# A change to a kernel

A Trainium2 kernel in Tile. Each change is traced through the code before it is run; then its result is given, and at the end why.

## The kernel

This version passes the check below.

~~~python
import math
from contextlib import ExitStack
import concourse.bass as bass
import concourse.tile as tile
from concourse import mybir
from concourse.bass import ts
from concourse.masks import make_identity
from concourse._compat import with_exitstack
F32 = mybir.dt.float32
BF16 = mybir.dt.bfloat16
I32 = mybir.dt.int32
U8 = mybir.dt.uint8
AF = mybir.ActivationFunctionType
ALU = mybir.AluOpType
AX = mybir.AxisListType
PSUM = bass.MemoryType.PSUM
P = 128
FMAX = 3.4028234663852886e38
MAGIC = 12582912.0
LN_EPS = 1e-5
LAG = 30.0
RMS_EPS = 1e-8
QUANT_EPS = 1e-5
@with_exitstack
def layer(
    ctx: ExitStack,
    tc: tile.TileContext,
    x: bass.AP,
    latent_ctx: bass.AP,
    mask: bass.AP,
    ln_x_g: bass.AP,
    ln_x_b: bass.AP,
    ln_l_g: bass.AP,
    ln_l_b: bass.AP,
    q_gamma: bass.AP,
    k_gamma: bass.AP,
    w_q: bass.AP,
    w_kv: bass.AP,
    w_out: bass.AP,
    b_out: bass.AP,
    w1: bass.AP,
    conv_w: bass.AP,
    conv_b: bass.AP,
    w2: bass.AP,
    out: bass.AP,
    behind: bass.AP | None,
):
    nc = tc.nc
    _, NL, D = x.shape
    NX = latent_ctx.shape[1]
    DH = q_gamma.shape[0]
    H = D // DH
    NPAIR = H * DH // P
    ND = D // P
    HID = w1.shape[0]
    NH = HID // P
    NQB = NL // P
    G = 256
    QPG = G // P
    NG = NL // G
    QW = 512
    NU = NL // QW
    NSUB = QW // P
    assert QW == 512 and NSUB * D == NPAIR * QW
    assert D == 256 and NPAIR == 2 and NL % 512 == 0
    x_t = x.rearrange("o (n p) d -> p (o n) d", p=P)
    out_t = out.rearrange("o (n p) d -> p (o n) d", p=P)
    NCB = (NX + P - 1) // P
    NLB = NL // P
    NKB = NCB + NLB
    NK = NKB * P
    const = ctx.enter_context(tc.tile_pool(name="const", bufs=1))
    sm = ctx.enter_context(tc.tile_pool(name="sm", bufs=4))
    ident = const.tile([P, P], F32, name="ident")
    make_identity(nc, ident)
    ident16 = const.tile([P, P], BF16, name="ident16")
    nc.vector.tensor_copy(ident16, ident)
    ones = const.tile([P, P], F32, name="ones")
    nc.gpsimd.memset(ones, 1.0)
    ones16 = const.tile([P, P], BF16, name="ones16")
    nc.vector.memset(ones16, 1.0)
    neg_half = const.tile([P, 2 * H], F32, name="neg_half")
    nc.gpsimd.memset(neg_half, -0.5)
    def inverse_root(x, floor, op, rows, shape, gpsimd=nc.gpsimd):
        gpsimd.tensor_scalar(x, x, floor, None, op)
        e = neg_half[:rows, : shape[-1]] if len(shape) == 1 else neg_half[
            :rows, : shape[0] * shape[1]
        ].rearrange("p (a b) -> p a b", a=shape[0])
        gpsimd.tensor_tensor(x, x, e, ALU.pow)
    wo_sb = const.tile([P, ND, D], F32, name="wo_sb")
    bo_sb = const.tile([P, D], F32, name="bo_sb")
    w1T = const.tile([P, ND, HID], BF16, name="w1T")
    w2T = const.tile([P, NH, D], BF16, name="w2T")
    cw_sb = const.tile([P, NH, 3], F32, name="cw_sb")
    cb_sb = const.tile([P, NH], F32, name="cb_sb")
    w_mean = const.tile([P, 2], F32, name="w_mean")
    maskc = const.tile([P, NCB], F32, name="maskc")
    OFF = 1
    xq_all = const.tile([P, ND, NL + 2 * OFF], BF16, name="xq_all")
    units1 = const.tile([P, NQB], F32, name="units1")
    for edge in (OFF - 1, OFF + NL):
        nc.gpsimd.memset(xq_all[:, :, edge : edge + 1], 0.0)
    q_un = [const.tile([P, NPAIR * QW], F32, name=f"q_un{g}") for g in range(NU)]
    qT = [t.rearrange("p (j q) -> p j q", j=NPAIR) for t in q_un]
    x1 = [q_un[qb // NSUB].rearrange("p (s d) -> p s d", d=D)[:, qb % NSUB, :] for qb in range(NQB)]
    NC = QW // 32
    sel = const.tile([P, NC], F32, name="sel")
    nc.vector.tensor_copy(sel, ident[:, 0:NC])
    for base in (32, 80, 112):
        nc.vector.tensor_tensor(sel, sel, ident[:, base : base + NC], ALU.add)
    second = const.tile([P, 1], F32, name="second")
    nc.vector.memset(second, 0.0)
    for base in (32, 96):
        nc.vector.memset(second[base : base + 32, :], -1.0)
    att = ExitStack()
    keys = att.enter_context(tc.tile_pool(name="keys", bufs=1))
    kT = keys.tile([P, NPAIR, NK], F32, name="kT")
    v_sb = keys.tile([P, NKB, D], F32, name="v_sb")
    if NX % P:
        nc.gpsimd.memset(kT[:, :, NX : NCB * P], 0.0)
        nc.gpsimd.memset(v_sb[:, NCB - 1, :], 0.0)
    mxp = att.enter_context(tc.tile_pool(name="mxp", bufs=1 if behind is None else 2))
    ps_1 = ctx.enter_context(tc.tile_pool(name="ps_1", bufs=1, space=PSUM))
    loop_ps = ExitStack()
    ps_b = loop_ps.enter_context(tc.tile_pool(name="ps_b", bufs=3, space=PSUM))
    ps_o = loop_ps.enter_context(tc.tile_pool(name="ps_o", bufs=1, space=PSUM))
    def big(name):
        return ps_b.tile([P, 2, 512], F32, tag="big", name=name)
    def bank(name, shape, dtype=F32):
        return ps_1.tile(shape, dtype, tag="bank", name=name)
    def halves(hh):
        return slice(hh * DH, (hh + 1) * DH)
    class InOrder:
        def __init__(self, engine):
            self.engine = engine
        def __getattr__(self, name):
            def call(*args, **kwargs):
                return tc.keep_in_program_order(getattr(self.engine, name)(*args, **kwargs))
            return call
    tensor, vector = InOrder(nc.tensor), InOrder(nc.vector)
    scalar, gpsimd = InOrder(nc.scalar), InOrder(nc.gpsimd)
    units = [(g, pr) for g in range(NU) for pr in range(NPAIR)]
    looked = [NCB] if behind is not None else [*range(NCB, NKB), *range(NCB)]
    NLK = len(looked)
    mxs = {}
    if behind is not None:
        near = const.tile([P, len(units)], F32, name="near")
    def raw_scores(u, j, st, start=True):
        g, pr = units[u]
        for hh in range(2):
            tensor.matmul(
                st[:, hh, :], kT[halves(hh), pr, ts(j, P)], qT[g][halves(hh), pr, :],
                start=start, stop=True,
            )
    def look(u, n):
        j = looked[n]
        st = big("sa")
        raw_scores(u, j, st)
        if behind is not None:
            mxs[u] = mxp.tile([P, 1], F32, tag="mxs", name="mxs")
            vector.tensor_reduce(
                mxs[u], st.rearrange("p h q -> p (h q)"), AX.X, ALU.max
            )
            return
        if n == 0:
            mxs[u] = mxp.tile([P, 2, NC, NLK], F32, tag="mxs", name="mxs")
        if j < NCB:
            sg = mxp.tile([P, 2, QW], F32, tag="sg", name="sg")
            scalar.activation(
                sg, st, AF.Identity, bias=maskc[:, j : j + 1]
            )
            st = sg
        vector.tensor_reduce(
            mxs[u][:, :, :, n], st.rearrange("p h (c i) -> p h c i", i=32), AX.X, ALU.max,
            apply_transpose=True,
        )
    shifts = {}
    beats = [*range(NCB, NCB + 4), *range(NCB), *range(NCB + 4, NKB)]
    beats = [beats[i : i + 3] for i in range(0, NKB, 3)]
    first_beat = beats[0]
    def column_maxima(u):
        if behind is not None:
            m = sm.tile([P, P], F32, tag="m4", name="m4", bufs=2)
            vector.tensor_copy(m, mxs.pop(u).to_broadcast([P, P]))
            return m
        m1 = sm.tile([P, 2 * NC], F32, tag="m1", name="m1", bufs=2)
        vector.tensor_reduce(
            m1, mxs.pop(u).rearrange("p h c j -> p (h c) j"), AX.X, ALU.max
        )
        m4 = sm.tile([P, 4, 2 * NC], F32, tag="m4", name="m4", bufs=2)
        vector.tensor_copy(m4, m1.unsqueeze(1).to_broadcast([P, 4, 2 * NC]))
        return m4
    def transpose_maxima(m4):
        tp = bank("tpm", [P, 2, P])
        tensor.transpose(
            tp[:, 0, :], m4 if behind is not None else m4.rearrange("p a b -> p (a b)"), ident
        )
        return tp
    def row_maxima(tp):
        if behind is not None:
            nm = sm.tile([P, 1], F32, tag="nm", name="nm", bufs=2)
            vector.tensor_reduce(nm, tp[:, 0, :], AX.X, ALU.max, negate=True)
            return tp, nm, None
        nm = sm.tile([P, 32], F32, tag="nm", name="nm", bufs=2)
        hi = sm.tile([P, 32], BF16, tag="hi", name="hi", bufs=2)
        for dst in (hi, nm):
            vector.tensor_reduce(
                dst, tp[:, 0, :].rearrange("p (a i) -> p i a", a=4), AX.X, ALU.max,
                negate=True,
            )
        return tp, nm, hi
    def place_maxima(u, tp, nm, hi):
        if behind is not None:
            bias = sm.tile([P, NCB + 1], F32, tag="bias", name="bias", bufs=2)
            vector.tensor_scalar(bias[:, :NCB], maskc, nm, None, ALU.add)
            vector.tensor_copy(bias[:, NCB:], nm)
            shifts[u] = bias
            return
        val = tp[:, 1, :32]
        vector.scalar_tensor_tensor(val, hi, second, nm, ALU.mult, ALU.add)
        rows = sm.tile([P, NC, 32], BF16, tag="rows", name="rows", bufs=2)
        vector.tensor_tensor(
            rows, val.unsqueeze(1).to_broadcast([P, NC, 32]),
            sel.unsqueeze(2).to_broadcast([P, NC, 32]), ALU.mult,
        )
        shifts[u] = rows.rearrange("p c i -> p (c i)")
    with tc.tile_pool(name="pro", bufs=1, side="right") as pro, tc.tile_pool(
        name="pw", bufs=2, side="right"
    ) as pw:
        groups = [(True, a, 4, P) for a in range(0, NL, 512)]
        for a in range(0, NX, 512):
            n = min(512, NX - a)
            groups.append((False, a, n // P, P) if n >= P else (False, a, 1, n))
        order = [0] + list(range(NL // 512, len(groups))) + list(range(1, NL // 512))
        groups = [groups[i] for i in order]
        toks = {}
        def load(i):
            latent, t0, nb, rows = groups[i]
            t = pw.tile([P, 4, D], F32, tag="tok", name="tok", bufs=8)
            if latent:
                nc.sync.dma_start(t, x_t[:, t0 // P : t0 // P + 4, :])
            else:
                nc.sync.dma_start(
                    t[:rows, :nb, :],
                    latent_ctx[0, t0 : t0 + nb * rows, :].rearrange("(b p) d -> p b d", p=rows),
                )
            toks[i] = t
        load(0)
        load(1)
        def column(name, src, engine):
            t = pro.tile([P, ND], F32, name=name)
            engine.dma_start(t, src.rearrange("(c p) -> p c", p=P))
            return t
        def head_column(name, src):
            t = pro.tile([P, 1], F32, name=name)
            for i in range(P // DH):
                nc.sync.dma_start(t[i * DH : (i + 1) * DH, :], src.rearrange("(d o) -> d o", o=1))
            return t
        lg, lb = column("lg", ln_l_g, nc.scalar), column("lb", ln_l_b, nc.scalar)
        wq_sb = pro.tile([P, ND, D], F32, name="wq_sb")
        nc.scalar.dma_start(wq_sb, w_q.rearrange("(c p) o -> p c o", p=P))
        wkv_sb = pro.tile([P, ND, 2 * D], F32, name="wkv_sb")
        nc.scalar.dma_start(wkv_sb, w_kv.rearrange("(c p) o -> p c o", p=P))
        qg, kg = head_column("qg", q_gamma), head_column("kg", k_gamma)
        xg, xb = column("xg", ln_x_g, nc.sync), column("xb", ln_x_b, nc.sync)
        mask8c = pro.tile([P, NCB], U8, name="mask8c")
        nc.gpsimd.memset(mask8c, 0)
        def load_rest():
            for n in range(2, len(groups)):
                load(n)
            full = NX // P
            nc.sync.dma_start(
                mask8c[:, :full], mask[0, : full * P].rearrange("(j p) -> p j", p=P)
            )
            if NX % P:
                nc.sync.dma_start(
                    mask8c[: NX % P, full : full + 1],
                    mask[0, full * P :].rearrange("(p o) -> p o", o=1),
                )
            fetch_weights()
            nc.sync.dma_start(wo_sb, w_out.rearrange("(c p) o -> p c o", p=P))
            nc.sync.dma_start(bo_sb, b_out.rearrange("(o d) -> o d", o=1).to_broadcast([P, D]))
            nc.sync.dma_start(cw_sb, conv_w.rearrange("(c p) o k -> p c (o k)", p=P))
            nc.sync.dma_start(cb_sb, conv_b.rearrange("(c p) -> p c", p=P))
        moments = {}
        def measure(i):
            latent, _, nb, rows = groups[i]
            t = toks[i]
            st = pw.tile([P, 4, 6], F32, tag="st", name="st")
            mv = pw.tile([P, 4, 2], F32, tag="mv", name="mv", bufs=3)
            rs = pw.tile([P, 4], F32, tag="rs", name="rs", bufs=3)
            for b in range(nb):
                vector.bn_stats(st[:rows, b, :], t[:rows, b, :])
            for b in range(nb):
                vector.bn_aggr(mv[:rows, b, :], st[:rows, b, :])
            r, v = rs[:rows, :nb], mv[:rows, :nb, 1]
            if latent:
                vector.tensor_scalar(r, v, 1.0 + LN_EPS, None, ALU.mult)
                inverse_root(r, LN_EPS * LN_EPS, ALU.add, rows, (nb,), gpsimd)
            else:
                vector.tensor_copy(r, v)
                inverse_root(r, LN_EPS, ALU.add, rows, (nb,), gpsimd)
            moments[i] = mv, rs
        def normalize(i):
            _, _, nb, rows = groups[i]
            t = toks[i]
            mv, rs = moments.pop(i)
            for b in range(nb):
                vector.tensor_scalar(
                    t[:rows, b, :], t[:rows, b, :], mv[:rows, b, 0:1], rs[:rows, b : b + 1],
                    ALU.subtract, ALU.mult,
                )
        feats = {}
        def to_features(i):
            latent, _, nb, rows = groups[i]
            g, b_ = (lg, lb) if latent else (xg, xb)
            n = nb * rows
            t = toks.pop(i)
            feats[i] = pw.tile([P, ND, 512], F32, tag="feat", name="feat")
            tp = big("tp")
            for c in range(ND):
                for b in range(nb):
                    tensor.transpose(
                        tp[:, c, b * rows : (b + 1) * rows], t[:rows, b, ts(c, P)],
                        ident[:rows, :rows],
                    )
            for c in range(ND):
                scalar.activation(
                    feats[i][:, c, :n], tp[:, c, :n], AF.Identity,
                    bias=b_[:, c : c + 1], scale=g[:, c : c + 1],
                )
        to_scale, to_place = [], []
        def head_norm(src, nb, rows, gamma, dst):
            raw = pw.tile([P, 2, D], F32, tag="raw", name="raw", bufs=4)
            sq = pw.tile([P, 2, D], F32, tag="sq", name="sq")
            ss = pw.tile([P, 2, H], F32, tag="ss", name="ss", bufs=4)
            scalar.activation(sq[:rows, :nb, :], src, AF.Square, scale=DH ** -0.5)
            scalar.copy(raw[:rows, :nb, :], src)
            vector.tensor_reduce(
                ss[:rows, :nb, :], sq[:rows, :nb, :].rearrange("p b (h d) -> p b h d", d=DH),
                AX.X, ALU.add,
            )
            s = ss[:rows, :nb, :]
            inverse_root(s, RMS_EPS * RMS_EPS, ALU.max, rows, (nb, H), gpsimd)
            def scale():
                raw_h = raw[:rows, :nb, :].rearrange("p b (h d) -> p b h d", d=DH)
                vector.tensor_tensor(
                    raw_h, raw_h, s.unsqueeze(3).to_broadcast([rows, nb, H, DH]), ALU.mult
                )
            def place():
                tp = ps_o.tile([P, NPAIR, 2 * P], F32, tag="ot", name="tph")
                for b in range(nb):
                    for j in range(NPAIR):
                        tensor.transpose(
                            tp[:, j, b * rows : (b + 1) * rows], raw[:rows, b, ts(j, P)],
                            ident[:rows, :rows],
                        )
                scalar.activation(dst, tp[:, :, : nb * rows], AF.Copy, scale=gamma)
            to_scale.append(scale)
            to_place.append(place)
        def project_kv(j, nb, rows, feat, c0):
            kv = big("kv")
            for b in range(nb):
                for c in range(ND):
                    tensor.matmul(
                        kv[:rows, b, :], feat[:, c, c0 + b * rows : c0 + (b + 1) * rows],
                        wkv_sb[:, c, :], start=(c == 0), stop=(c == ND - 1),
                    )
            head_norm(
                kv[:rows, :nb, :D], nb, rows, kg, kT[:, :, j * P : j * P + nb * rows]
            )
            scalar.copy(v_sb[:rows, j : j + nb, :], kv[:rows, :nb, D:])
        def project_q(qb, feat, c0):
            qp = big("qp")[:, :, :D]
            for b in range(2):
                for c in range(ND):
                    tensor.matmul(
                        qp[:, b, :], feat[:, c, c0 + b * P : c0 + (b + 1) * P], wq_sb[:, c, :],
                        start=(c == 0), stop=(c == ND - 1),
                    )
            g, s = divmod(qb, NSUB)
            head_norm(qp, 2, P, qg, qT[g][:, :, s * P : (s + 2) * P])
        def parts(i):
            latent, t0, nb, rows = groups[i]
            feat = feats.pop(i)
            for b in range(0, nb, 2):
                if latent:
                    yield lambda b=b: project_q(t0 // P + b, feat, b * P)
                n = min(2, nb - b)
                j = t0 // P + b + (NCB if latent else 0)
                yield lambda j=j, n=n, b=b: project_kv(j, n, rows, feat, b * P)
        w_parts = [[], []]
        def fetch_weights():
            for i, w in enumerate((w1, w2)):
                src = w.rearrange("(k a p) d -> p k a d", p=P, k=2)
                for k in range(2):
                    t = pro.tile([P, 4 * D], F32, name=f"w_sb{i}{k}")
                    nc.sync.dma_start(t.rearrange("p (a d) -> p a d", d=w.shape[1]), src[:, k])
                    w_parts[i].append(t)
        def weight_steps(i):
            part = pro.tile([P, 2], F32, name=f"part{i}")
            wr = pro.tile([P, 1], F32, name=f"wr{i}")
            wi = pro.tile([P, NH * D], BF16, name=f"wi{i}")
            wm = w_mean[:, i : i + 1]
            for k, f in enumerate(w_parts[i]):
                vector.tensor_reduce(
                    part[:, k : k + 1], f, AX.X, ALU.add, apply_absolute_value=True
                )
            yield
            tot = bank("tot", [P, 1])
            for k in range(2):
                tensor.matmul(tot, ones, part[:, k : k + 1], start=(k == 0), stop=(k == 1))
            vector.tensor_scalar(wm, tot, 1.0 / (D * HID), QUANT_EPS, ALU.mult, ALU.max)
            vector.reciprocal(wr, wm)
            yield
            for k, f in enumerate(w_parts[i]):
                vector.tensor_scalar(f, f, wr, MAGIC, ALU.mult, ALU.add)
                vector.tensor_scalar(f, f, MAGIC + 1.0, MAGIC - 1.0, ALU.min, ALU.max)
                vector.tensor_scalar(wi[:, ts(k, 4 * D)], f, -MAGIC, None, ALU.add)
                yield
            w3 = wi.rearrange("p (a d) -> p a d", d=(w1, w2)[i].shape[1])
            for k in range(ND):
                tp = big("tpw")[:, 0, :].bitcast(BF16).rearrange("p (n r) -> p n r", n=NH)
                for n in range(NH):
                    tensor.transpose(
                        tp[:, n, :], w3[:, n, ts(k, P)] if i == 0 else w3[:, k, ts(n, P)], ident16
                    )
                if i == 0:
                    vector.tensor_copy(w1T[:, k, :], tp.rearrange("p n r -> p (n r)"))
                else:
                    vector.tensor_copy(w2T[:, :, ts(k, P)], tp)
                yield
        weight_work = [step for i in range(2) for step in [weight_steps(i)] * 6]
        maxima_work = []
        if NLK == 1:
            box = {}
            maxima_work += [
                lambda: look(0, 0), lambda: box.update(m=column_maxima(0)),
                lambda: box.update(m=transpose_maxima(box["m"])),
                lambda: place_maxima(0, *row_maxima(box["m"])),
            ]
        measure(0)
        normalize(0)
        to_features(0)
        measure(1)
        load_rest()
        for i in range(len(groups)):
            pieces = list(parts(i))
            for n, part in enumerate(pieces):
                part()
                if len(to_scale) > 1:
                    to_scale.pop(0)()
                if (i, n) == (0, 0):
                    vector.tensor_scalar(qg, qg, DH ** -0.5, None, ALU.mult)
                    normalize(1)
                elif i and weight_work:
                    next(weight_work.pop(0))
                if n == (i == 0):
                    if i + 1 < len(groups):
                        to_features(i + 1)
                    if i + 2 < len(groups):
                        measure(i + 2)
                if len(to_place) > 2:
                    to_place.pop(0)()
                if (i, n) == (2, 0):
                    vector.tensor_scalar(maskc, mask8c, FMAX, -FMAX, ALU.mult, ALU.add)
                if i > 1 and maxima_work:
                    maxima_work.pop(0)()
                if n == len(pieces) - 1 and i + 2 < len(groups):
                    normalize(i + 2)
        early = []
        while to_scale:
            to_scale.pop(0)()
        for step in weight_work:
            next(step)
        if NLK == 1:
            for j in first_beat:
                st = big("st")
                raw_scores(0, j, st)
                early.append(st)
                if len(early) > 1 and to_place:
                    to_place.pop(0)()
        while to_place:
            to_place.pop(0)()
        if NLK > 1:
            for n in range(NLK):
                look(0, n)
            place_maxima(0, *row_maxima(transpose_maxima(column_maxima(0))))
    plan = {}
    FRONT, MID, END, LATE = range(4)
    def at(k, call, when):
        plan.setdefault((k, when), []).append(call)
    def quant_scales(amax, n, vector=nc.vector):
        vector.tensor_scalar(amax, amax, QUANT_EPS, None, ALU.max)
        sc = sm.tile([P, QPG], F32, tag="qsc", name="qsc")
        vector.reciprocal(sc[:, :n], amax)
        vector.tensor_scalar(sc[:, :n], sc[:, :n], 127.0, None, ALU.mult)
        return sc
    def product_units(amax, i):
        vector.tensor_scalar(amax, amax, w_mean[:, i : i + 1], 1.0 / 127.0, ALU.mult, ALU.mult)
    def as_rows(cols, n):
        cm = sm.tile([P, QPG, P], F32, tag="cm", name="cm", bufs=2)
        for i in range(n):
            gpsimd.tensor_scalar(cm[:, i, :], ones, cols[:, i : i + 1], None, ALU.mult)
        return cm
    def repeat_rows(tp, cm):
        for i in range(QPG):
            tensor.transpose(tp[:, i, :], cm[:, i, :], ident)
    wk = ctx.enter_context(tc.tile_pool(name="wk", bufs=1, side="right"))
    ptp = ctx.enter_context(tc.tile_pool(name="ptp", bufs=6, side="right"))
    acp = ctx.enter_context(tc.tile_pool(name="acp", bufs=2, side="right"))
    with att:
        def scores(u, j):
            st = big("st")
            if behind is not None:
                raw_scores(u, j, st)
                return st
            rows = shifts[u]
            for hh in range(2):
                tensor.matmul(
                    st[:, hh, :], ones16[halves(hh), :], rows[halves(hh), :],
                    start=True, stop=False,
                )
            raw_scores(u, j, st, start=False)
            return st
        def exponential(u, j, st):
            pt = ptp.tile([P, 2, QW], F32, tag="pt", name="pt")
            if behind is not None:
                i = min(j, NCB)
                bias = shifts[u][:, i : i + 1]
            else:
                bias = maskc[:, j : j + 1] if j < NCB else 0.0
            scalar.activation(pt, st, AF.Exp, bias=bias)
            return pt
        def attend(u, j, pt, ot, first, last):
            g, pr = units[u]
            for hh in range(2):
                h = 2 * pr + hh
                tensor.matmul(
                    ot[halves(hh), :], v_sb[:, j, h * DH : (h + 1) * DH], pt[:, hh, :],
                    start=first, stop=last,
                )
        def add_dma(dst, src, first):
            if first:
                gpsimd.dma_start(dst, src)
            else:
                gpsimd.dma_start(dst, src, accum_op=ALU.add)
        def add_up(u, b, n, pt, sums):
            acc, acd, acv = sums
            if (n == 0 or (n == 1 and b % 2)) and (u < len(units) - 1 or b < NB - 3):
                i = 3 * (b // 2) + b % 2 + n
                add_dma(sums[i % 2], pt, i < 2)
            elif b == 0 and n == 1:
                vector.tensor_copy(acv, pt)
            else:
                vector.tensor_tensor(acv, acv, pt, ALU.add)
        def finish_unit(k, u, sums, dst):
            box = {}
            acc, acd, acv = sums
            end = u == len(units) - 1
            def join(part):
                vector.tensor_tensor(acv, acv, part, ALU.add)
            def denominators():
                box["dn"] = bank("dn", [P, QW])
                sum_rows(box["dn"], [acv])
            def divide():
                box["r"] = wk.tile([P, QW], F32, tag="r", name="r")
                vector.reciprocal(box["r"], box["dn"])
                vector.tensor_tensor(dst, dst, box["r"], ALU.mult)
            at(k - 2 if end else k + 1, lambda: join(acc), FRONT)
            at(k - 1 if end else k + 2, lambda: join(acd), FRONT)
            if not end:
                at(k + 2, denominators, MID)
                at(k + 2, divide, END)
                at(k + 3, lambda: compare(u, box["r"]), END)
        def sum_rows(dn, terms):
            for n, term in enumerate(terms):
                for hh in range(2):
                    tensor.matmul(
                        dn[halves(hh), :], ones[:, :DH], term[:, hh, :],
                        start=(n == 0), stop=(n == len(terms) - 1),
                    )
        def compare(u, r):
            if behind is None:
                return
            within = wk.tile([P, QW], BF16, tag="within", name="within")
            vector.tensor_scalar(within, r, math.exp(LAG), None, ALU.is_le)
            vector.scalar_tensor_tensor(within, r, math.exp(-LAG), within, ALU.is_ge, ALU.mult)
            vector.tensor_reduce(near[:, u : u + 1], within, AX.X, ALU.min)
        def block_steps(qb, oT, sub, po):
            box = {}
            def project_out():
                box["po"] = po()
                for c in range(ND):
                    tensor.matmul(
                        box["po"], oT[:, c, ts(sub, P)], wo_sb[:, c, :],
                        start=(c == 0), stop=(c == ND - 1),
                    )
            def residual():
                vector.tensor_tensor(x1[qb], box["po"], x1[qb], ALU.add)
                st = sm.tile([P, 6], F32, tag="st3", name="st3")
                box["mv"] = sm.tile([P, 2], F32, tag="mv3", name="mv3")
                vector.bn_stats(st, x1[qb])
                vector.bn_aggr(box["mv"], st)
            def inverse_deviation():
                inverse_root(box["mv"][:, 1:2], LN_EPS, ALU.add, P, (1,), gpsimd)
            def normalize():
                box["y"] = wk.tile([P, D], F32, tag="y", name="y")
                vector.tensor_scalar(
                    box["y"], x1[qb], box["mv"][:, 0:1], box["mv"][:, 1:2], ALU.subtract, ALU.mult
                )
                vector.tensor_reduce(
                    units1[:, qb : qb + 1], box["y"], AX.X, ALU.max, apply_absolute_value=True
                )
                box["sc"] = quant_scales(units1[:, qb : qb + 1], 1, vector)
            def quantize():
                vector.tensor_scalar(box["y"], box["y"], box["sc"][:, 0:1], None, ALU.mult)
                box["yq"] = wk.tile([P, D], BF16, tag="yq", name="yq", bufs=2)
                vector.tensor_scalar(box["yq"], box["y"], MAGIC, -MAGIC, ALU.add, ALU.add)
            def transpose():
                t0 = OFF + qb * P
                tp = bank("tpy", [P, 2, P])
                yT = tp[:, 0, :].bitcast(BF16).rearrange("p (c t) -> p c t", c=ND)
                for c in range(ND):
                    tensor.transpose(yT[:, c, :], box["yq"][:, ts(c, P)], ident16)
                tensor.transpose(tp[:, 1, :], box["cm"][:, 0, :], ident)
                scalar.copy(xq_all[:, :, t0 : t0 + P], yT)
                scalar.copy(ib_all[:, 1 + qb * P : 1 + (qb + 1) * P], tp[:, 1, :])
            def bias():
                gpsimd.tensor_tensor(x1[qb], x1[qb], bo_sb, ALU.add)
            def unit_row():
                product_units(units1[:, qb : qb + 1], 0)
                box["cm"] = as_rows(units1[:, qb : qb + 1], 1)
            return (
                bias, project_out, residual, inverse_deviation, normalize, quantize, unit_row,
                transpose,
            )
        def finish_block(k, *args):
            steps = block_steps(*args, lambda: bank("po", [P, D]))
            for n, call in zip((-1, 0, 0, 1, 2, 2, 2, 3), steps):
                at(k + n, call, MID if call is steps[1] else END)
        fp = att.enter_context(tc.tile_pool(name="fp", bufs=1 if behind is None else 2))
        ib_all = fp.tile([P, NL + 2], F32, name="ib_all", bufs=1)
        for edge in (0, NL + 1):
            nc.gpsimd.memset(ib_all[:, edge : edge + 1], 0.0)
        NP = NH // 2
        NC2 = NH // 2
        groups_ = [{} for _ in range(NG)]
        chunk = {}
        where = {
            "ph": big, "py": lambda: big("py")[:, 0, :D],
            "t": lambda: fp.tile([P, G, NC2], F32, tag="t", name="t", bufs=3),
        }
        def hidden(s):
            g, c = s // NP, s % NP * 2
            ph = where["ph"]("ph")
            for j in range(2):
                for k in range(ND):
                    tensor.matmul(
                        ph[:, j, : G + 2], w1T[:, k, ts(c + j, P)],
                        xq_all[:, k, OFF - 1 + g * G : OFF + 1 + g * G + G], start=(k == 0), stop=(k == ND - 1),
                    )
            chunk[s] = {"ph": ph}
        def dequantize(s):
            t0 = s // NP * G
            h = fp.tile([P, 2, G + 2], F32, tag="h", name="h", bufs=2)
            vector.tensor_tensor(
                h, chunk[s]["ph"][:, :, : G + 2],
                ib_all[:, t0 : t0 + G + 2].unsqueeze(1).to_broadcast([P, 2, G + 2]), ALU.mult,
            )
            chunk[s]["h"] = h
        def taps(s):
            c = s % NP * 2
            h = chunk[s]["h"]
            pre = fp.tile([P, 2, G], F32, tag="pre", name="pre", bufs=3)
            side = fp.tile([P, 3, G], F32, tag="side", name="side")
            chunk[s].update(pre=pre, side=side)
            for n, j, tap in ((1, 1, 0), (2, 1, 2), (0, 0, 0)):
                scalar.activation(
                    side[:, n, :], h[:, j, tap : G + tap], AF.Copy,
                    scale=cw_sb[:, c + j, tap : tap + 1],
                )
            for j in range(2):
                vector.tensor_scalar(
                    pre[:, j, :], h[:, j, 1 : G + 1], cw_sb[:, c + j, 1:2], cb_sb[:, c + j : c + j + 1],
                    ALU.mult, ALU.add,
                )
        def last_tap(s):
            c = s % NP * 2
            h, pre, side = chunk[s]["h"], chunk[s]["pre"], chunk[s]["side"]
            gpsimd.tensor_tensor(side[:, 1, :], side[:, 1, :], side[:, 2, :], ALU.add)
            vector.scalar_tensor_tensor(
                pre[:, 0, :], h[:, 0, 2 : G + 2], cw_sb[:, c, 2:3], pre[:, 0, :], ALU.mult, ALU.add
            )
            gpsimd.tensor_tensor(pre, pre, side[:, 0:2, :], ALU.add)
        def silu(s):
            g, c = s // NP, s % NP * 2
            if c % NC2 == 0:
                groups_[g].setdefault("t", []).append(where["t"]())
            t = groups_[g]["t"][-1][:, :, c % NC2 : c % NC2 + 2]
            scalar.activation(t.rearrange("p t c -> p c t"), chunk.pop(s)["pre"], AF.Silu)
        def diagonals(n):
            t = acp.tile([P, 2, QW], F32, tag="ac", name="dg", bufs=3).rearrange("p h q -> p (h q)")
            for i in range(6):
                c, tap = 4 * n + 2 * (i // 3), i % 3
                gpsimd.tensor_scalar(t[:, ts(i, P)], ident, cw_sb[:, c, tap : tap + 1], None, ALU.mult)
                chunk[c, tap] = t[:, ts(i, P)]
        def end_taps(s):
            c = s % NP * 2
            h = chunk[s]["h"]
            pre = fp.tile([P, 2, G], F32, tag="pre", name="pre", bufs=3)
            side = fp.tile([P, 3, G], F32, tag="side", name="side")
            chunk[s].update(pre=pre, side=side)
            scalar.activation(
                pre[:, 1, :], h[:, 1, 1 : G + 1], AF.Identity,
                bias=cb_sb[:, c + 1 : c + 2], scale=cw_sb[:, c + 1, 1:2],
            )
            scalar.activation(side[:, 1, :], h[:, 1, 0:G], AF.Copy, scale=cw_sb[:, c + 1, 0:1])
        def end_convolve(s):
            c = s % NP * 2
            for tap in range(3):
                tensor.matmul(
                    chunk[s]["ph"][:, 0, :G], chunk[c, tap], chunk[s]["h"][:, 0, tap : G + tap],
                    start=(tap == 0), stop=(tap == 2),
                )
        def end_last_tap(s):
            c = s % NP * 2
            h, pre, side = chunk[s]["h"], chunk[s]["pre"], chunk[s]["side"]
            vector.scalar_tensor_tensor(
                pre[:, 1, :], h[:, 1, 2 : G + 2], cw_sb[:, c + 1, 2:3], pre[:, 1, :],
                ALU.mult, ALU.add,
            )
            gpsimd.tensor_tensor(pre[:, 1, :], pre[:, 1, :], side[:, 1, :], ALU.add)
        def end_silu(s, j):
            g, c = s // NP, s % NP * 2
            if c % NC2 == 0 and j == 0:
                groups_[g].setdefault("t", []).append(where["t"]())
            t = groups_[g]["t"][c // NC2][:, :, c % NC2 + j]
            if j == 0:
                scalar.activation(t, chunk[s]["ph"][:, 0, :G], AF.Silu, bias=cb_sb[:, c : c + 1])
            else:
                scalar.activation(t, chunk.pop(s)["pre"][:, 1, :], AF.Silu)
        def magnitudes(g, i):
            b = groups_[g]
            m = fp.tile([P, G], F32, tag="m", name="m", bufs=2)
            vector.tensor_reduce(m, b["t"][i], AX.X, ALU.max, apply_absolute_value=True)
            if i:
                vector.tensor_tensor(m, m, b["m"], ALU.max)
            b["m"] = m
        def columns(g):
            b = groups_[g]
            b["tp"] = bank("tpa", [P, QPG, P])
            for i in range(QPG):
                tensor.transpose(b["tp"][:, i, :], b["m"][:, ts(i, P)], ident)
        def scales(g):
            b = groups_[g]
            b["unit"] = sm.tile([P, QPG], F32, tag="am2", name="am2")
            vector.tensor_reduce(b["unit"], b.pop("tp"), AX.X, ALU.max)
            sc = quant_scales(b["unit"], QPG, vector)
            b["cm"] = as_rows(sc, QPG)
            product_units(b["unit"], 1)
        def scales_spread(g):
            tb = bank("tpb", [P, QPG, P])
            repeat_rows(tb, groups_[g].pop("cm"))
            groups_[g]["tb"] = fp.tile([P, G], F32, tag="tb", name="tb")
            scalar.copy(groups_[g]["tb"], tb.rearrange("p i t -> p (i t)"))
        def rounding(g, i):
            b = groups_[g]
            t = b["t"][i]
            vector.tensor_tensor(
                t, t, b["tb"].unsqueeze(2).to_broadcast([P, G, NC2]), ALU.mult
            )
            if i == 0:
                b["hq"] = fp.tile([P, G, NH], BF16, tag="hq", name="hq", bufs=1)
            vector.tensor_scalar(b["hq"][:, :, ts(i, NC2)], t, MAGIC, -MAGIC, ALU.add, ALU.add)
        def product(g, i):
            b = groups_[g]
            py = where["py"]()
            for c in range(NH):
                tensor.matmul(
                    py, b["hq"][:, ts(i, P), c], w2T[:, c, :], start=(c == 0), stop=(c == NH - 1)
                )
            qb = g * QPG + i
            res = fp.tile([P, D], F32, tag="res", name="res")
            vector.scalar_tensor_tensor(
                res, py, b["unit"][:, i : i + 1], x1[qb], ALU.mult, ALU.add
            )
            nc.sync.dma_start(out_t[:, qb, :], res)
        def feed_forward(g, k, slots, pace=2):
            for n in range(slots):
                s, t = g * NP + n, k + n * pace
                for m, call in (
                    (-1, hidden), (-1, dequantize), (0, taps), (1, last_tap), (3, silu),
                ):
                    at(t + m, lambda call=call, s=s: call(s), LATE)
                if n % 2:
                    at(t + 4, lambda n=n: magnitudes(g, n // 2), LATE)
            if slots < NP:
                return
            t = k + NP * pace
            for m, call in (
                (3, columns), (3, scales), (4, scales_spread), (4, lambda g: rounding(g, 0)),
                (5, lambda g: rounding(g, 1)), (6, lambda g: product(g, 0)),
                (6, lambda g: product(g, 1)),
            ):
                at(t + m, lambda call=call: call(g), LATE)
        NB = len(beats)
        AHEAD = NB - 4 if NLK > 1 else 1
        pts = {}
        def unit_beat(k):
            u, b = divmod(k, NB)
            return (u, b, beats[b]) if u < len(units) else (u, b, [])
        for j in beats[0]:
            pts[0, j] = exponential(0, j, early.pop(0) if early else scores(0, j))
        for g, k in enumerate((30, 48, 56, 68)):
            feed_forward(g, k, NP)
        feed_forward(4, 76, 1)
        at(NB * len(units) - 6, lambda: diagonals(0), LATE)
        at(NB * len(units) - 2, lambda: diagonals(1), LATE)
        oT = mx = ot = sums = None
        for k in range(len(units) * NB):
            u, b, blocks = unit_beat(k)
            v, _, following = unit_beat(k + 1)
            g, pr = units[u]
            ahead = u + 1 < len(units)
            if b == 0:
                if pr == 0:
                    oT = wk.tile([P, NPAIR, QW], F32, tag="oT", name="oT", bufs=2)
                ot = ps_o.tile([P, QW], F32, tag="ot", name="ot")
                sums = [
                    acp.tile([P, 2, QW], F32, tag=t[:2], name=t, bufs=b_)
                    for t, b_ in (("acc", 3), ("acd", 3), ("vec", 2))
                ]
                finish_unit(k + NB, u, sums, oT[:, pr, :])
            if b == NB - 1 and pr == NPAIR - 1:
                nc.sync.dma_start(
                    q_un[g].rearrange("p (s d) -> p s d", d=D), x_t[:, ts(g, NSUB), :]
                )
            for call in plan.pop((k, FRONT), []):
                call()
            for n, j in enumerate(blocks):
                if ahead or b < NB - 1:
                    add_up(u, b, n, pts[u, j], sums)
            last_pts = [pts[u, j] for j in blocks]
            for j in following:
                pts[v, j] = exponential(v, j, scores(v, j))
            if ahead:
                for n in range(NLK):
                    if n * AHEAD // NLK == b:
                        look(u + 1, n)
                if b == AHEAD:
                    mx = column_maxima(u + 1)
            if ahead and b == AHEAD + 2:
                mx = transpose_maxima(mx)
                place_maxima(u + 1, *row_maxima(mx))
            for call in plan.pop((k, MID), []):
                call()
            for n, j in enumerate(blocks):
                attend(u, j, pts.pop((u, j)), ot, (b, n) == (0, 0), (b, n) == (NB - 1, len(blocks) - 1))
            if b == NB - 1:
                vector.tensor_copy(oT[:, pr, :], ot)
            for call in plan.pop((k, END), []):
                call()
            if b == NB - 1 and pr == NPAIR - 1 and ahead:
                for sub in range(NSUB):
                    finish_block(k + 5 + sub, g * NSUB + sub, oT, sub)
            for call in plan.pop((k, LATE), []):
                call()
        loop_ps.close()
        ps_h = att.enter_context(tc.tile_pool(name="ps_h", bufs=2, space=PSUM))
        ps_y = att.enter_context(tc.tile_pool(name="ps_y", bufs=3, space=PSUM))
        def y_bank(name):
            return ps_y.tile([P, QW], F32, tag="y", name=name)
        where.update(
            ph=lambda name: ps_h.tile([P, 2, 512], F32, tag="ph", name=name),
            py=lambda: y_bank("py")[:, :D],
            t=lambda: ptp.tile([P, 2, QW], F32, tag="pt", name="t").rearrange(
                "p h q -> p (h q)"
            ).rearrange("p (t c) -> p t c", c=NC2),
        )
        BIAS, PO, RESIDUAL, INVERSE, NORM, QUANT, ROW, TURN = range(8)
        dn = y_bank("dn")
        r = wk.tile([P, QW], F32, tag="r", name="r")
        sum_rows(dn, [*last_pts, sums[2]])
        def divide_part(sub):
            part = oT[:, NPAIR - 1, ts(sub, P)]
            vector.reciprocal(r[:, ts(sub, P)], dn[:, ts(sub, P)])
            vector.tensor_tensor(part, part, r[:, ts(sub, P)], ALU.mult)
        pos = {}
        def po(sub):
            if sub % 2 == 0:
                pos[sub // 2] = y_bank("po")
            return pos[sub // 2][:, ts(sub % 2, D)]
        steps = [
            block_steps(NQB - NSUB + sub, oT, sub, lambda sub=sub: po(sub)) for sub in range(NSUB)
        ]
        def run(sub, *names):
            for n in names:
                steps[sub][n]()
        def head(i):
            if i == 0:
                for sub in range(2):
                    divide_part(sub)
                    run(sub, PO)
                run(0, RESIDUAL, INVERSE)
            if i in (1, 2):
                divide_part(i + 1)
                run(i + 1, PO)
            if 1 <= i <= NSUB:
                run(i - 1, NORM, QUANT, ROW)
                if i < NSUB:
                    run(i, RESIDUAL, INVERSE)
        rest = [call for key in sorted(plan) for call in plan.pop(key)]
        slots = list(range(4 * NP + 1, NG * NP))
        N = len(slots)
        def tick(i):
            if 0 <= i - 2 < N:
                end_silu(slots[i - 2], 1)
            if 0 <= i - 1 < N:
                end_silu(slots[i - 1], 0)
            if i < N:
                dequantize(slots[i])
            if 0 <= i - 1 < N:
                end_last_tap(slots[i - 1])
            if i < N:
                end_taps(slots[i])
            for g in range(4, NG):
                n = i - ((g - 4) * NP - 1)
                if n == 4:
                    magnitudes(g, 0)
                if n == 6:
                    magnitudes(g, 1)
                    columns(g)
                    scales(g)
                if n == 7:
                    scales_spread(g)
                if n == 8:
                    rounding(g, 0)
                    rounding(g, 1)
                    product(g, 0)
                    product(g, 1)
            if i + 1 < N:
                hidden(slots[i + 1])
            if i < N:
                end_convolve(slots[i])
            if 1 <= i <= NSUB:
                run(i - 1, TURN)
        for sub in range(NSUB):
            run(sub, BIAS)
        hidden(slots[0])
        for i in range(N + 6):
            head(i)
            tick(i)
            if i >= 2 and rest:
                rest.pop(0)()
            if i == N:
                compare(len(units) - 1, r)
        assert not rest
    if behind is not None:
        worst = sm.tile([P, 1], F32, tag="worst", name="worst")
        nc.vector.tensor_reduce(worst, near, AX.X, ALU.min)
        nc.vector.tensor_scalar(worst, worst, 0.5, None, ALU.is_lt)
        many = bank("many", [P, 1])
        nc.tensor.matmul(many, ones, worst, start=True, stop=True)
        nc.vector.tensor_copy(behind, many)
@with_exitstack
def kernel_body(ctx: ExitStack, tc: tile.TileContext, *args: bass.AP):
    flags = ctx.enter_context(tc.tile_pool(name="flags", bufs=1))
    behind = flags.tile([P, 1], I32, name="behind")
    layer(tc, *args, behind)
    count = tc.nc.values_load(behind[0:1, 0:1], min_val=0, max_val=P)
    with tc.If(count > 0):
        layer(tc, *args, None)
_INS = [
    'x', 'ctx_1024', 'mask_BxS2_bk0',
    'L0_xattn_ln_x_g', 'L0_xattn_ln_x_b', 'L0_xattn_ln_l_g', 'L0_xattn_ln_l_b',
    'L0_xattn_q_gamma', 'L0_xattn_k_gamma', 'L0_xattn_W_q', 'L0_xattn_W_kv', 'L0_xattn_W_out',
    'L0_xattn_b_out', 'L0_ffn_w1', 'L0_ffn_conv_w', 'L0_ffn_conv_b', 'L0_ffn_w2',
]
_OUTS = [((1, 2048, 256), 'float32')]
def kernel(**inputs):
    import numpy as _np
    import concourse.bacc as _bacc
    import concourse.tile as _tile
    from concourse import mybir as _mybir
    from concourse.bass_utils import run_bass_kernel_spmd as _run
    nc = _bacc.Bacc("TRN2", target_bir_lowering=False, num_devices=1)
    arrays, args = {}, []
    for name in _INS:
        a = _np.ascontiguousarray(inputs[name])
        arrays[f"in_{name}_dram"] = a
        args.append(nc.dram_tensor(f"in_{name}_dram", a.shape, _mybir.dt.from_np(a.dtype), kind="ExternalInput").ap())
    for i, (shape, dtype) in enumerate(_OUTS):
        dt = _mybir.dt.from_np(_np.dtype(dtype))
        args.append(nc.dram_tensor(f"out_{i}_dram", shape, dt, kind="ExternalOutput").ap())
    with _tile.TileContext(nc) as tc:
        kernel_body(tc, *args)
    r = _run(nc, [arrays], core_ids=[0])
    got = tuple(r.results[0][f"out_{i}_dram"] for i in range(len(_OUTS)))
    return got[0]
~~~

## The check

Each version is built for the chip and then run in the instruction-level simulator with its race detector on. The run must end, and the outputs must be finite and agree with the reference within bounds. A version can fail by a data race, a semaphore race, a deadlock, NaN or inf, wrong values, a read of memory that it has not written, or a refusal by the build. The simulator fills memory that was never written with NaN and refuses most reads of bytes that still belong to an earlier tile. Tile gives a tile its slot at its first write; tiles of one tag take their slots in the order in which the code first writes them, while other ready work may be reordered; a deadlock over slots is found when the kernel is built.

## Change 1, to the kernel above

~~~diff
--- before.py
+++ after.py
@@ -491,13 +491,12 @@
     def at(k, call, when):
         plan.setdefault((k, when), []).append(call)
     def quant_scales(amax, n, vector=nc.vector):
-        vector.tensor_scalar(amax, amax, QUANT_EPS, None, ALU.max)
+        vector.tensor_scalar(amax, amax, QUANT_EPS, 1.0 / 127.0, ALU.max, ALU.mult)
         sc = sm.tile([P, QPG], F32, tag="qsc", name="qsc")
         vector.reciprocal(sc[:, :n], amax)
-        vector.tensor_scalar(sc[:, :n], sc[:, :n], 127.0, None, ALU.mult)
         return sc
     def product_units(amax, i):
-        vector.tensor_scalar(amax, amax, w_mean[:, i : i + 1], 1.0 / 127.0, ALU.mult, ALU.mult)
+        vector.tensor_scalar(amax, amax, w_mean[:, i : i + 1], None, ALU.mult)
     def as_rows(cols, n):
         cm = sm.tile([P, QPG, P], F32, tag="cm", name="cm", bufs=2)
         for i in range(n):
@@ -699,47 +698,30 @@
                 groups_[g].setdefault("t", []).append(where["t"]())
             t = groups_[g]["t"][-1][:, :, c % NC2 : c % NC2 + 2]
             scalar.activation(t.rearrange("p t c -> p c t"), chunk.pop(s)["pre"], AF.Silu)
-        def diagonals(n):
-            t = acp.tile([P, 2, QW], F32, tag="ac", name="dg", bufs=3).rearrange("p h q -> p (h q)")
-            for i in range(6):
-                c, tap = 4 * n + 2 * (i // 3), i % 3
+        def diagonals(n, tag):
+            t = acp.tile([P, 2, QW], F32, tag=tag, name="dg", bufs={"ac": 3, "ve": 2}[tag])
+            t = t.rearrange("p h q -> p (h q)")
+            for i in range(8):
+                c, tap = divmod(8 * n + i, 3)
                 gpsimd.tensor_scalar(t[:, ts(i, P)], ident, cw_sb[:, c, tap : tap + 1], None, ALU.mult)
                 chunk[c, tap] = t[:, ts(i, P)]
-        def end_taps(s):
-            c = s % NP * 2
-            h = chunk[s]["h"]
-            pre = fp.tile([P, 2, G], F32, tag="pre", name="pre", bufs=3)
-            side = fp.tile([P, 3, G], F32, tag="side", name="side")
-            chunk[s].update(pre=pre, side=side)
-            scalar.activation(
-                pre[:, 1, :], h[:, 1, 1 : G + 1], AF.Identity,
-                bias=cb_sb[:, c + 1 : c + 2], scale=cw_sb[:, c + 1, 1:2],
-            )
-            scalar.activation(side[:, 1, :], h[:, 1, 0:G], AF.Copy, scale=cw_sb[:, c + 1, 0:1])
         def end_convolve(s):
             c = s % NP * 2
-            for tap in range(3):
-                tensor.matmul(
-                    chunk[s]["ph"][:, 0, :G], chunk[c, tap], chunk[s]["h"][:, 0, tap : G + tap],
-                    start=(tap == 0), stop=(tap == 2),
-                )
-        def end_last_tap(s):
-            c = s % NP * 2
-            h, pre, side = chunk[s]["h"], chunk[s]["pre"], chunk[s]["side"]
-            vector.scalar_tensor_tensor(
-                pre[:, 1, :], h[:, 1, 2 : G + 2], cw_sb[:, c + 1, 2:3], pre[:, 1, :],
-                ALU.mult, ALU.add,
-            )
-            gpsimd.tensor_tensor(pre[:, 1, :], pre[:, 1, :], side[:, 1, :], ALU.add)
-        def end_silu(s, j):
+            for j in range(2):
+                for tap in range(3):
+                    tensor.matmul(
+                        chunk[s]["ph"][:, j, :G], chunk[c + j, tap], chunk[s]["h"][:, j, tap : G + tap],
+                        start=(tap == 0), stop=(tap == 2),
+                    )
+        def end_silu(s):
             g, c = s // NP, s % NP * 2
-            if c % NC2 == 0 and j == 0:
+            if c % NC2 == 0:
                 groups_[g].setdefault("t", []).append(where["t"]())
-            t = groups_[g]["t"][c // NC2][:, :, c % NC2 + j]
-            if j == 0:
-                scalar.activation(t, chunk[s]["ph"][:, 0, :G], AF.Silu, bias=cb_sb[:, c : c + 1])
-            else:
-                scalar.activation(t, chunk.pop(s)["pre"][:, 1, :], AF.Silu)
+            for j in range(2):
+                scalar.activation(
+                    groups_[g]["t"][c // NC2][:, :, c % NC2 + j], chunk[s]["ph"][:, j, :G], AF.Silu,
+                    bias=cb_sb[:, c + j : c + j + 1],
+                )
         def magnitudes(g, i):
             b = groups_[g]
             m = fp.tile([P, G], F32, tag="m", name="m", bufs=2)
@@ -764,13 +746,18 @@
             repeat_rows(tb, groups_[g].pop("cm"))
             groups_[g]["tb"] = fp.tile([P, G], F32, tag="tb", name="tb")
             scalar.copy(groups_[g]["tb"], tb.rearrange("p i t -> p (i t)"))
-        def rounding(g, i):
+        def scaling(g, i, engine):
             b = groups_[g]
             t = b["t"][i]
-            vector.tensor_tensor(
+            engine.tensor_tensor(
                 t, t, b["tb"].unsqueeze(2).to_broadcast([P, G, NC2]), ALU.mult
             )
-            if i == 0:
+        def rounding(g, i, scale=True):
+            b = groups_[g]
+            t = b["t"][i]
+            if scale:
+                scaling(g, i, vector)
+            if "hq" not in b:
                 b["hq"] = fp.tile([P, G, NH], BF16, tag="hq", name="hq", bufs=1)
             vector.tensor_scalar(b["hq"][:, :, ts(i, NC2)], t, MAGIC, -MAGIC, ALU.add, ALU.add)
         def product(g, i):
@@ -815,8 +802,8 @@
         for g, k in enumerate((30, 48, 56, 68)):
             feed_forward(g, k, NP)
         feed_forward(4, 76, 1)
-        at(NB * len(units) - 6, lambda: diagonals(0), LATE)
-        at(NB * len(units) - 2, lambda: diagonals(1), LATE)
+        for n, (k, tag) in enumerate(((7, "ac"), (5, "ve"), (2, "ac"))):
+            at(NB * len(units) - k, lambda n=n, tag=tag: diagonals(n, tag), LATE)
         oT = mx = ot = sums = None
         for k in range(len(units) * NB):
             u, b, blocks = unit_beat(k)
@@ -914,44 +901,41 @@
         slots = list(range(4 * NP + 1, NG * NP))
         N = len(slots)
         def tick(i):
-            if 0 <= i - 2 < N:
-                end_silu(slots[i - 2], 1)
             if 0 <= i - 1 < N:
-                end_silu(slots[i - 1], 0)
+                end_silu(slots[i - 1])
             if i < N:
                 dequantize(slots[i])
-            if 0 <= i - 1 < N:
-                end_last_tap(slots[i - 1])
-            if i < N:
-                end_taps(slots[i])
             for g in range(4, NG):
                 n = i - ((g - 4) * NP - 1)
-                if n == 4:
+                if n == 3:
                     magnitudes(g, 0)
-                if n == 6:
+                if n == 5:
                     magnitudes(g, 1)
                     columns(g)
                     scales(g)
+                if n == 6:
+                    scales_spread(g)
+                    scaling(g, 0, gpsimd)
                 if n == 7:
-                    scales_spread(g)
-                if n == 8:
-                    rounding(g, 0)
                     rounding(g, 1)
-                    product(g, 0)
-                    product(g, 1)
+                    rounding(g, 0, False)
             if i + 1 < N:
                 hidden(slots[i + 1])
             if i < N:
                 end_convolve(slots[i])
             if 1 <= i <= NSUB:
                 run(i - 1, TURN)
+            for g in range(4, NG):
+                if i == (g - 4) * NP + 6:
+                    product(g, 0)
+                    product(g, 1)
         for sub in range(NSUB):
             run(sub, BIAS)
         hidden(slots[0])
         for i in range(N + 6):
             head(i)
             tick(i)
-            if i >= 2 and rest:
+            if i >= 1 and rest:
                 rest.pop(0)()
             if i == N:
                 compare(len(units) - 1, r)
~~~

### Trace

1. The hunks, in order.
 - `quant_scales` folds 1/127 into `amax` and drops the 127 multiply. `product_units` drops its 1/127.
 - `diagonals(n, tag)` makes 8 blocks per tile in `acp`, tag "ac" or "ve". `end_taps` and `end_last_tap` go. `end_convolve` covers both `ph` halves, and `end_silu` reads both from PSUM.
 - `scaling` is split from `rounding`, and `hq` is made on first need.
 - The plan has three `diagonals` calls, at K-7, K-5 and K-2.
 - `tick` is retimed, `scaling(g, 0, gpsimd)` is new, products move to the end of the tick, and `rest` starts at i = 1.

2. Sizes. `w_sb` tiles are [P, 4*D] over k=2, so HID = 1024, NH = 8, NP = NC2 = 4, NG = 8, and there are 8 units. NX is not printed. If NB were 8 (K = 64), nearly all of `feed_forward(3)`, which starts at 68, would fall into `rest`: over 19 calls for 19 pops, against `assert not rest`. The start beats fix NB. `feed_forward(0, 30)` needs block 2's column by its hidden at 29, and that TURN runs at (2*NB-1)+5+2+3, which is 29 for NB = 10. The start at 48 agrees: block 4 turns at 39+5+3 = 47. So NB = 10, K = 80.

3. Quantization. New `amax` = max(amax, eps)/127, and its reciprocal is 127/amax. Does every `product_units` follow a `quant_scales` on the same column? `normalize` scales `units1[:, qb]` before `unit_row`; `scales(g)` calls `quant_scales(b["unit"])` and then `product_units(b["unit"], 1)`. Both hold, so the unit is amax/127*w_mean, as before up to last-bit rounding. The operands are immediates or the SBUF column `w_mean`. Closed.

4. Diagonal indices. `divmod(8*n+i, 3)`: n=0 gives (0,0)..(2,1), n=1 gives (2,2)..(5,0), n=2 gives (5,1)..(7,2). That is all 24 pairs. Eight blocks of 128 fill the 1024 columns exactly. Tuple keys cannot meet the integer keys of `chunk`.

5. "ac" slots, 3 of them. Unit 6 is closed by `finish_unit(70, ...)`: join(acc) at 71 FRONT, join(acd) at 72 FRONT. Unit 7 first writes acc at 70 and acd at 71, after that FRONT. Does dg0 at beat 73 LATE meet a full tag? At 73 the live tiles are unit 7's acc and acd, so the third slot is free. dg2 at 78 LATE follows join(acc) of unit 7 at K-2 = 78 FRONT, which is its last reader: accumulating DMAs stop after b = 6, beat 76. Unit 7's acd joins at 79 and keeps its own slot. No cycle.

6. "ve" slots, 2 of them. Unit 6's vec is last read by `denominators` at 72 MID. Unit 7's vec is written from 70 and is read at the end by `sum_rows`. dg1 at 75 takes unit 6's slot. `t[:2]` of "vec" is "ve" and bufs 2 agrees. Nothing later asks for either tag, so the diagonals may live to the end.

7. `end_convolve`. At tick i the vector engine runs `dequantize`, reading both banks of `ph`, and PE then overwrites `ph[:, j, :G]`, j = 0, 1. Can the second half start before the read ends? Both are accesses of one tile and Tile orders them. Each j is its own 2 KiB bank, and tap 0 has start=True. The Trainium skill on PSUM says that clears the bits of that bank only, so j=1's group does not disturb j=0's. The stationary operand is a 128x128 fp32 block, the moving operand is `h[:, j, tap:G+tap]` with tap+G ≤ 258, the width of `h`. The first slot, 17, has c = 2 and uses (2,*) and (3,*), all made by beat 75.

8. `end_silu` at tick i handles slot i-1 before `hidden(slots[i+1])`. With `ps_h` at 2, slot i+1 takes the place of i-1, whose last reader is that silu. `h` has 2 slots and is read last at its own tick. Slot 17 writes `t[0]` of group 4, made by `silu(16)` at 76+3 = 79; slot 18 has c=4 and appends `t[1]`. The centre tap is diagonal (c+j, 1) and the conv bias enters through `bias=`, so the removed `pre` and `side` have no reader left in the tail.

9. Retimed magnitudes. Group 4: n = i+1. `magnitudes(4,0)` at i=2 needs slot 17, silu at tick 1. `magnitudes(4,1)` at i=4 needs slots 18 and 19, silus at ticks 2 and 3. Group 5: slots 20 to 23 finish at ticks 4 to 7, with magnitudes at 6 and 8. Group 7: slot 31 has index 14, silu at 15, and `magnitudes(7,1)` runs at 16. All are ready.

10. `cm` (2 slots) and "bank" (1 slot) at tick 4. head(4) writes ROW(3)'s cm, then `scales(4)` writes the other; ROW(2)'s was read by TURN(2) at tick 3. The bank goes tpa, read by `scales`, then tpy for TURN(3), then tpb at tick 5. Each is read before the next first write. Scales(3)'s cm, made at 79, is now read by `rest` at i=1, before ROW(1) in head(2) needs its slot.

11. `rest` holds keys from 80 on: scales_spread(3), rounding(3,0), rounding(3,1), product(3,0), product(3,1). They run at i = 1..5. `hq` has one slot: does group 4's tile at i=6 collide? product(3,1) ran at i=5, so it is released. The later `hq` tiles come at 10, 14 and 18, after the products at 6, 10 and 14. `tb` with bufs=1: group 3's is read at i=2 and 3, group 4's is written at i=5, read at 5 and 6, and group 5's comes at 9.

12. `scaling(4, 0, gpsimd)` at i=5 takes `t[0]` and `tb`, both SBUF, so the ban on GPSIMD touching PSUM is not met. `tb` is written by the ScalarE copy just above. `rounding(4,1)` runs first at i=6, creates `hq` and fills 4:8; `rounding(4,0,False)` fills 0:4 from the t scaled exactly once. The cross-engine dependency is on one tile. The Trainium skill on GPSIMD warns of Pool reads of another core's partitions; here each core stays in its own.

13. `product(g)` at i = 4(g-4)+6 equals n = 7, later in the same tick than both roundings. The last is i=18 of 0..20. The y slots: dn is freed by divide_part(3) in head(2), po pair 0 by head(1), po pair 1 by head(3); the first py is at i=4. `hidden` order against TURN is unchanged: slot 20 needs block 12, turned at tick 1, and is issued at tick 2.

14. Weighing: no fault was found. The riskiest new access is dg0 taking an "ac" slot at beat 73, one beat earlier than before. It closes because join(acd) of unit 6 is at `k + 2` = 72 FRONT. Next is `hq` at i=6, closed by `if i >= 1 and rest`. The change in rounding of scales is of last-bit size. The forecast is a pass.

Verdict before the run: it passes the check (chance of passing: 90 in 100).

### Result

The version passed the check. It also gave the right result on a Trainium2 chip.

## Why change 1 passed

A near version deadlocked:

~~~text
DeadlockException: Deadlock detected!
Tile hq_4210 (needed by I-4211, InstTensorScalarPtr from kernel.py::138) is waiting for a slot of tag 'hq' (without tag= or offset=, a tile's tag is its name) of pool 'fp' (bufs=1); all of that tag's slots are held by hq_4118.
If the tiles on a line above must be live at the same time, raise bufs= for their tag or give some of them another tag.
  line 980, in kernel: with _tile.TileContext(nc) as tc:
~~~

From that version to this one:

~~~diff
--- before.py
+++ after.py
@@ -936,5 +936,5 @@
             head(i)
             tick(i)
-            if i >= 2 and rest:
+            if i >= 1 and rest:
                 rest.pop(0)()
             if i == N:
~~~

`hq` has `bufs=1`, so group 4's tile needs group 3's last reader, `product(3, 1)`, to be done first. The plan leaves five calls for `rest`: `scales_spread(3)`, two of `rounding`, two of `product`. With `if i >= 1 and rest:` they run at i = 1 to 5. `rounding(g, 1)` at `n == 7` asks for group 4's `hq` in tick 6, after `product(3, 1)` at i = 5.

The near version has `i >= 2`. The pops fall at i = 2 to 6, and the fifth stands after `tick(6)`. `rounding(4, 1)` then asks for `hq` while group 3's tile still has a reader that comes later in the code. The InOrder wrapper (`keep_in_program_order`) keeps that reader's matmuls behind the earlier work on their queue. The message reports this: tag 'hq', pool 'fp' (bufs=1), a waiting InstTensorScalarPtr, the slot held by hq_4118. That hq_4118 is group 3's and hq_4210 group 4's is likely; the message names no group.

The rule, one slot for a tag with `bufs=1`, held until its tile's last use is done, comes from the message and the code. In the passing kernel before the change, `rounding` stood at `n == 8`, i = 7, one trip after the last pop at i = 6, so `i >= 2` sufficed there.

The trace in hindsight. Step 11 decided it: it counted the five calls to i = 1..5 and set them against `hq` at i=6, and step 14 named `if i >= 1 and rest`. The near run confirms that count.

Step 2: "19 calls for 19 pops" holds for the kernel before the change; the changed loop, i = 1 to 20, gives 20 pops. NB = 10 survives.

Step 10: "before ROW(1) in head(2) needs its slot" is false. `TURN(0)` in tick 1 reads ROW(0)'s cm, so that one of the two slots is free for ROW(1) in head(2), whenever scales(3)'s cm is read.

NX is not printed; NB was inferred from the schedule. The build settles the slot doubts of steps 5, 6, 10 and 13. The chip run gave the right result.

To carry over. When a retimed schedule makes a tile of a bufs=1 tag earlier and `keep_in_program_order` pins the queues, find the trip where the previous tile's last reader is issued, including leftovers popped after the tick, and require it to precede the work on its queue that needs the new tile, or raise `bufs=` for the tag.
